# A change to a kernel

A Trainium2 kernel in raw Bass. Each change is traced through the code before it is run; then its result is given, and at the end why.

## The inputs

The reference program's inputs, by name, type and shape:

~~~text
L0_attn_inputs: float32 [4, 2048, 256]
L0_attn_rotation_params: float32 [16, 16]
L0_attn_entangle_params: float32 [16, 16]
L0_ffn_W_r: float32 [256, 256]
L0_ffn_W_k: float32 [256, 256]
L0_ffn_W_v: float32 [256, 256]
L0_ffn_mu_r: float32 [256]
L0_ffn_mu_k: float32 [256]
L1_attn_wq: float32 [256, 256]
L1_attn_wk: float32 [256, 256]
L1_attn_wv: float32 [256, 256]
L1_attn_w1: float32 [1024, 256]
L1_attn_b1: float32 [1024]
L1_attn_w2: float32 [256, 1024]
L1_attn_b2: float32 [256]
L1_attn_g1: float32 [256]
L1_attn_be1: float32 [256]
L1_attn_g2: float32 [256]
L1_attn_be2: float32 [256]
L1_ffn_w_gate: int32 [768, 256]
L1_ffn_w_up: int32 [768, 256]
L1_ffn_w_down: int32 [256, 768]
~~~

## The kernel

This version passes the check below. Parts that the changes do not touch are left out, as marked.

~~~python
import concourse.bass as bass
from concourse import mybir
from concourse.alu_op_type import AluOpType as ALU
from contextlib import ExitStack
F32, FP16, I32 = mybir.dt.float32, mybir.dt.float16, mybir.dt.int32
ACT = mybir.ActivationFunctionType
AX = mybir.AxisListType
P = 128
B, T, C = 4, 2048, 256
EPS = 1e-5
H, D = 16, 16
NHD = B * H
BB = T // P
NB = B * BB
BANK = 512
QC = T // BANK
GH = P // D
GROUPS = NHD // GH
# ... lines 19 to 21 left out
ROUNDS = QC
ROUND_AT, GENERAL_AT = 8, 8
PARTS = 3
STRIP = 64
PARTS_MAX = 2
BIAS = 2 * D
LAST = 3 * D
COPIES = (0, STRIP)
OPERAND_SCALE, LOW_SCALE, MAX_SCALE = 2.0 ** 2, 2.0 ** 11, 2.0 ** 15
TINY = 1e-30
SAFE = 75.0
PROBS = 4
XBUFS = 2
QUARTERS = 4
NORM_AT = ROUNDS
UNITS = [[0], [1]] + [[g, g + 1] for g in range(2, GROUPS, 2)]
# ... lines 38 to 42 left out
CB = T // N
K4 = N // P
KC = C // P
F1, F2 = 1024, 768
M1, M2 = F1 // P, F2 // P
HG, DG = 4, 32
# ... lines 49 to 54 left out
FLOAT_WEIGHTS = (("wr", KC, C), ("wk", KC, C), ("wv", KC, C), ("aq", KC, C), ("akv", KC, 2 * C), ("w1", KC, F1), ("w2", M1, C),
                 ("mu_r", 1, KC), ("mu_k", 1, KC), ("b1", 1, M1))
INT_WEIGHTS = (("wg", KC, F2), ("wu", KC, F2), ("wd", M2, C))
ROWS = ("b2", "g1", "be1", "g2", "be2")
FLOAT_COLS = sum(k * n for _, k, n in FLOAT_WEIGHTS)
INT_COLS = sum(k * n for _, k, n in INT_WEIGHTS)
# ... lines 61 to 96 left out
class Chain:
    def __init__(self, eng, sem, base=0):
        self.eng, self.sem, self.base, self.n = eng, sem, base, 0
    def done(self, ins):
        ins.then_inc(self.sem, 1)
        self.n += 1
    def wait(self):
        self.eng.wait_ge(self.sem, self.base + self.n)
    def link(self, ins):
        self.done(ins)
        self.wait()
# ... lines 108 to 112 left out
def softmax_attention(nc, x_in, rot, ent, floats, ints, rows, weight_mem, row_mem, narrow, ident, heads_out, W, x2_dram, n2_dram, q_dram, kv_sums, layer_sem):
    with ExitStack() as ctx:
        sb = lambda n, s, d=F32: ctx.enter_context(nc.sbuf_tensor(n, s, d))
        sem = lambda n: ctx.enter_context(nc.semaphore(n))
        xs = sb("xs", [P, XBUFS * BB, C])
        result = sb("result", [P, 2, BB, D])
        identb = sb("identb", [P, P], FP16)
        neghalf = sb("neghalf", [P, BB])
        rot_row, ent_row = sb("rot_row", [P, C]), sb("ent_row", [P, C])
        width, root, inverse_root = sb("width", [P, KC]), sb("root", [P, KC]), sb("inverse_root", [P, KC])
        rot_col, ent_col = sb("rot_col", [P, KC]), sb("ent_col", [P, KC])
        q_factor, k_factor = sb("q_factor", [P, KC]), sb("k_factor", [P, KC])
        stats, mv, ve, rstd = sb("stats", [P, BB, 6]), sb("mv", [P, BB, 2]), sb("ve", [P, BB]), sb("rstd", [P, BB])
# ... lines 126 to 131 stand in the diff
        qk = sb("qk", [P, 2, BANK])
        parts = sb("parts", [P, 2 * PARTS, BANK], FP16)
        qT = [sb(f"qT{i}", [P, T], FP16) for i in range(2)]
        kT = [sb(f"kT{i}", [P, T], FP16) for i in range(2)]
        vals = [sb(f"vals{i}", [P, BB, 32]) for i in range(2)]
        sums = sb("sums", [P, BANK])
        recip = sb("recip", [P, QC, QC])
        chunk_max, neg_max = sb("chunk_max", [P, BB, QC]), sb("neg_max", [P, BB])
        max_split = sb("max_split", [P, BB, P], FP16)
# ... lines 141 to 153 left out
        split_dram = nc.dram_tensor("split_dram", [GROUPS, 2 * PARTS, P, T], FP16, kind="Internal").ap()
        ps = ctx.enter_context(nc.psum_tensor("ps", [P, 8, BANK], F32))
        SCORES = [ps[:, 2 * s:2 * s + 2, :].rearrange("p a n -> p (a n)") for s in range(SLOTS)]
        ACC = ps[:, 6, :]
# ... lines 158 to 164 stand in the diff
        split_stored = sem("split_stored")
        bound_step, bound_ready, widest_ready, flags_ready = sem("bound_step"), sem("bound_ready"), sem("widest_ready"), sem("flags_ready")
        qk_loaded = [sem(f"qk_loaded{i}") for i in range(2)]
        bias_clear, vals_ready, operands_ready = sem("bias_clear"), sem("vals_ready"), sem("operands_ready")
        scores_ready, exps_done, probs_free = sem("scores_ready"), sem("exps_done"), sem("probs_free")
        acc_free, sums_ready, result_full, recip_ready, result_read = (sem(n) for n in ("acc_free", "sums_ready", "result_full", "recip_ready", "result_read"))
        max_full, max_free, max_ready, max_step = sem("max_full"), sem("max_free"), sem("max_ready"), sem("max_step")
        heads_stored = [sem(f"heads_stored{i}") for i in range(2)]
        waited = sem("waited")
        fr_step, fr_full, fr_read = sem("fr_step"), sem("fr_full"), sem("fr_read")
        def norm_here(group, e):
            return (group // KC + 1) * QUARTERS + e - NORM_AT if group % KC == 0 and group // KC + 1 < B and NORM_AT <= e < NORM_AT + QUARTERS else None
        def bounds_here(group, e):
            for unit in UNITS[1:]:
                at = group - unit[0] + 1, e - ROUNDS
# ... lines 180 to 182 left out
        def parts_of(group, r):
            return probs[:, r, :].bitcast(FP16)[:, 0:2 * PARTS * BANK].rearrange("p (s n) -> p s n", s=2 * PARTS) if group == 0 else parts[:, :, :]
        MAX_USES = BB * QC + 2
# ... lines 186 to 211 stand in the diff
                    sp.wait_ge(scores_ready, (head - 1) * HALVES)
                src = split_dram[bass.ds(group, 1), :, e * D:(e + 1) * D, :].rearrange("g s p t -> (g s) p t")
                for at in COPIES:
                    sp.dma_start(qT[buf][at:at + 2 * D, :], src[0:2]).then_inc(qk_loaded[buf], 16)
# ... lines 216 to 221 stand in the diff
                for stored in heads_stored:
                    sp.wait_ge(stored, 16 * (c // CB + 1) * H // 2)
                if c > 0:
# ... lines 225 to 240 left out
                    sp.wait_ge(layer_sem("q_done"), c - 1)
                    sp.dma_start(q_dram[c - 2], flat(fr_q)).then_inc(layer_sem("q_stored"), 16)
            def store_result(head, buf):
# ... lines 244 to 257 stand in the diff
                    if e + 1 < GH:
                        load_operands(head + 1, group, e + 1)
                    elif not last:
# ... lines 261 to 266 stand in the diff
                        store_round(group + 1, e)
                    if e == 1 and group % KC == 0 and XBUFS <= group // KC + 1 < B:
                        load_x(group // KC + 1)
                    for step in steps_in(head, ROUND_AT, BB):
# ... lines 271 to 281 left out
        def _(pool):
            pool.memset(neghalf[:, :], -0.5).then_inc(pool_init, 1)
            for m in (ident, identb):
                pool.memset(m[:, :], 0.0).then_inc(pool_init, 1)
            pool.wait_ge(pool_init, 3)
            for m in (ident, identb):
                pool.affine_select(out=m[:, :], in_=m[:, :], compare_op=ALU.not_equal, fill=1.0, base=0,
                                   pattern=[[-1, P]], channel_multiplier=1).then_inc(consts, 1)
            def inverse_std(n):
                blocks = slice(n % QUARTERS * QC, (n % QUARTERS + 1) * QC)
                pool.wait_ge(var_ready, n + 1)
                pool.tensor_tensor(rstd[:, blocks], ve[:, blocks], neghalf[:, blocks], ALU.pow).then_inc(rstd_ready, 1)
# ... lines 294 to 301 stand in the diff
                    if at == here and 0 <= c - lag < EARLY:
                        pool.wait_ge(layer_sem("ve_" + l), c - lag + 1)
                        ve, rstd = (fr_ve_n2, fr_rstd_n2) if l == "n2" else (fr_ve[l], fr_rstd[l])
# ... lines 305 to 310 stand in the diff
                for step in steps_in(head, 0, GENERAL_AT):
                    front(step)
                if norm_here(group, e) is not None:
                    inverse_std(norm_here(group, e))
                if bounds_here(group, e) is not None and bounds_here(group, e)[1]:
                    widest_of(unit_of(bounds_here(group, e)[0] * GH))
                for step in steps_in(head, GENERAL_AT, BB):
# ... lines 318 to 321 left out
        def _(pe):
            pe.wait_ge(consts, 2)
            pe.sem_inc(probs_free, PROBS)
            pe.sem_inc(acc_free, 1)
            pe.sem_inc(max_free, 1)
            pe.sem_inc(result_read, 1)
            def turn_round(group, r):
                pe.wait_ge(round_staged, group * ROUNDS + r + 1)
                for k in range(QC):
                    last = nc.tensor.transpose(TURN[:, k * P:(k + 1) * P], staged[:, k, :], ident[:, :])
                last.then_inc(round_full, 1)
            def half_scores(i, slot, buf):
                j, half = i // 2, i % 2
                for n in range(2):
                    q0 = half * T // 2 + n * BANK
                    rows = slice(COPIES[n], COPIES[n] + STRIP)
                    last = nc.tensor.matmul(SCORES[slot][:, n * BANK:(n + 1) * BANK], kT[buf][rows, j * P:(j + 1) * P],
                                            qT[buf][rows, q0:q0 + BANK], start=True, stop=True)
# ... lines 340 to 346 stand in the diff
                    for c in range(QC):
                        pe.wait_ge(max_free, head * MAX_USES + k * QC + c + 1)
                        nc.tensor.matmul(TURN, qT[buf][:, bass.ds(k * P, P)], kT[buf][:, c * BANK:(c + 1) * BANK],
                                         start=True, stop=True).then_inc(max_full, 1)
                pe.wait_ge(max_ready, head + 1)
                for r in range(2):
                    pe.wait_ge(max_free, head * MAX_USES + BB * QC + r + 1)
                    for k in range(BB // 2):
                        last = nc.tensor.transpose(TURNB[:, k * P:(k + 1) * P], max_split[:, r * BB // 2 + k, :], identb[:, :])
                    last.then_inc(max_full, 1)
# ... lines 357 to 363 stand in the diff
                turn_round(0, r)
            pe.wait_ge(round_read, ROUNDS)
            def first_scores(general):
                if general:
                    general_scores(0, 0, 0)
                else:
                    pe.sem_inc(max_full, MAX_USES)
# ... lines 371 to 375 left out
            def tok_out(dst, x, blk, w, k):
                return nc.tensor.matmul(dst, x[:, k, blk * P:(blk + 1) * P], w[:, k, :], start=(k == 0), stop=(k == KC - 1))
            def front(step, part, head, rounds):
# ... lines 379 to 386 left out
                half = TURN.rearrange("p (b n) -> p b n", b=2)[:, part, :]
                if stage in ("turn_n0", "turn_n1", "turn_u0", "turn_u1"):
                    src, ready = (fr_a, layer_sem("n1_done")) if stage[5] == "n" else (fr_u, layer_sem("u_done"))
# ... lines 390 to 396 left out
                if stage in ("mix_r0", "mix_r1"):
                    if part == 0:
                        pe.wait_ge(weights_loaded, 48)
# ... lines 400 to 435 left out
            def key_block(head, j):
                group, e, buf, last = head // GH, head % GH, head % 2, head + 1 == NHD
# ... lines 438 to 456 left out
            def next_scores(head, j):
                group, e, buf, last = head // GH, head % GH, head % 2, head + 1 == NHD
# ... lines 459 to 472 left out
            def second_half(head, general):
                if head + 1 < NHD and not general:
                    pe.sem_inc(max_full, MAX_USES)
# ... lines 476 to 484 left out
                if pieces(head, BB):
                    pe.wait_ge(fr_read, pieces(head, BB))
# ... lines 487 to 501 left out
            for i, unit in enumerate(UNITS):
                pe.wait_ge(flags_ready, i + 1)
                pe.sem_inc(waited, 1)
# ... lines 505 to 511 left out
        def _(act):
            def front(step):
                c, at = step // PERIOD, step % PERIOD
                if at == 7 and 0 <= c < EARLY:
                    act.wait_ge(layer_sem("r_mm"), c + 1)
                    nc.scalar.activation(flat(fr_a), flat(fr_a), ACT.Tanh, scale=0.5).then_inc(layer_sem("r_read"), 1)
                if at == 5 and 0 <= c - 1 < EARLY:
                    act.wait_ge(layer_sem("k_low"), c)
                    nc.scalar.activation(flat(fr_k), flat(fr_k), ACT.Exp).then_inc(layer_sem("k_exp_done"), 1)
# ... lines 521 to 526 stand in the diff
                    if half == 0:
                        for step in steps_in(group * GH + at // HALVES, j, j + 1):
                            front(step)
                    j = at // 2
                    if half == 0:
                        act.wait_ge(probs_free, group * GH * BB + j + 1)
                    act.wait_ge(scores_ready, group * GH * HALVES + at + 1)
                    nc.scalar.activation(probs[:, j % PROBS, half * T // 2:(half + 1) * T // 2], SCORES[slot_of(at)], ACT.Exp,
                                         scale=OPERAND_SCALE ** -2).then_inc(exps_done, 1)
        @block.vector
# ... lines 537 to 590 stand in the diff
                    ins = V.tensor_scalar(qk[:, i, :], TURN, factor[:, group % KC:group % KC + 1], None, ALU.mult)
                ins.then_inc(round_read, 1)
                dve.wait_ge(round_read, group * ROUNDS + r + 1)
                high, low, high_down = out[:, 0:PARTS + 1:PARTS, :], out[:, 1:2 * PARTS:PARTS + 1, :], out[:, 2:PARTS + 2:2, :]
                ch.link(V.tensor_copy(high, qk[:, :, :]))
                V.tensor_scalar(high_down, high, 1 / LOW_SCALE, None, ALU.mult)
                ch.link(V.tensor_tensor(qk[:, :, :], qk[:, :, :], high, ALU.subtract))
                ch.link(V.tensor_scalar(low, qk[:, :, :], LOW_SCALE, None, ALU.mult))
                dve.sem_inc(parts_ready, 1)
            def bounds(group, last):
                unit = unit_of(group * GH)
                first = (group - UNITS[unit][0]) * GH
                ch = Chain(dve, bound_step, group * 6 + unit)
                for at in range(0, GH, GH // 2):
                    heads = slice(first + at, first + at + GH // 2)
# ... lines 606 to 609 left out
                if last:
                    V.tensor_reduce(widest[:, 0, :], bound[:, 0:first + GH, :].rearrange("p h k -> p (h k)"), AX.X, ALU.max).then_inc(bound_ready, 1)
                    dve.wait_ge(widest_ready, unit + 1)
                    ch.link(V.tensor_scalar(flags[:, unit:unit + 1], widest[:, 1, :], SAFE, None, ALU.is_gt))
                    dve.sem_inc(flags_ready, 1)
            def weights_of_group(group, at):
                first = group % KC * GH * D + at * D
                w = rot_row[:, first:first + GH // 2 * D]
                return w.rearrange("p (h d) -> p h d", h=GH // 2).unsqueeze(2).broadcast_to([P, GH // 2, BB, D])
            def prepare(head, group, e, general):
                buf = e % 2
# ... lines 621 to 626 left out
                else:
                    dve.sem_inc(bias_clear, 1)
                V.tensor_copy(vals[buf][:, :, 0:D], xs[:, bass.ds(group // KC % XBUFS * BB, BB), bass.ds(group % KC * P + e * D, D)]).then_inc(vals_ready, 1)
                if general:
                    with dve.Fori(0, BB) as k:
                        for c in range(QC):
                            dve.wait_ge(max_full, head * MAX_USES + k * QC + c + 1)
                            V.tensor_reduce(chunk_max[:, bass.ds(k, 1), c], TURN, AX.X, ALU.max).then_inc(max_free, 1)
                    dve.wait_ge(max_free, head * MAX_USES + BB * QC + 1)
# ... lines 636 to 640 left out
                    ch.wait()
                    for at in COPIES:
                        ch.done(V.scalar_tensor_tensor(cut(at, 1), neg_max[:, :], 1 / (len(COPIES) * MAX_SCALE), cut(at, 0), ALU.mult, ALU.subtract))
                    ch.wait()
                    dve.sem_inc(max_ready, 1)
                    dve.wait_ge(bias_clear, head + 1)
                    for r in range(2):
                        dve.wait_ge(max_full, head * MAX_USES + BB * QC + r + 1)
# ... lines 649 to 652 left out
                    dve.sem_inc(waited, 1)
                else:
                    dve.sem_inc(max_free, MAX_USES)
                    dve.sem_inc(max_ready, 1)
                    dve.sem_inc(max_step, MAX_STEPS)
                dve.wait_ge(bias_clear, head + 1)
                dve.wait_ge(vals_ready, head + 1)
                dve.sem_inc(operands_ready, 1)
            def finish(head, group, e):
                dve.wait_ge(probs_free, head * BB + BB + PROBS)
                V.tensor_copy(sums[:, :], ACC).then_inc(sums_ready, 1)
                dve.wait_ge(sums_ready, head + 1)
                dve.sem_inc(acc_free, 1)
                dve.wait_ge(result_full, head + 1)
                turned = TURN.rearrange("p (t c d) -> p t c d", t=QC, c=QC)
                V.reciprocal(recip[:, :, :], turned[:, :, :, D]).then_inc(recip_ready, 1)
                dve.wait_ge(recip_ready, head + 1)
                dst = result[:, e % 2, :, :].rearrange("p (c t) d -> p t c d", c=QC)
                if not (isinstance(head, int) and head < 2):
                    dve.wait_ge(heads_stored[e % 2], (group * (GH // 2) + e // 2) * 16)
                V.tensor_tensor(dst, turned[:, :, :, 0:D], recip[:, :, :].unsqueeze(3).broadcast_to([P, QC, QC, D]), ALU.mult).then_inc(result_read, 1)
# ... lines 674 to 687 left out
            def front_read(step):
                stage, c = piece_of(step)
                if stage is not None:
# ... lines 691 to 722 left out
                    fch.wait()
                    dve.sem_inc(fr_read, 1)
                    for last, name in (("mix_r1", layer_sem("r_mm")), ("mix_k1", layer_sem("k_act_done")), ("turn_u1", layer_sem("uT_done")), ("k1", layer_sem("k_low")), ("v1", layer_sem("v_read")), ("q1", layer_sem("q_low"))):
                        if stage == last:
                            dve.sem_inc(name, 1)
            def front_chain(step):
# ... lines 729 to 731 left out
                if at == 1 and 0 <= c < EARLY:
# ... lines 733 to 736 left out
                    fch.wait()
# ... lines 738 to 740 left out
                    fch.wait()
                    dve.sem_inc(layer_sem("mixed"), 1)
# ... lines 743 to 748 left out
                if at == 11 and 0 <= c < EARLY:
                    fch.link(front_apply("f", blk(fr_a), blk(fr_a), c))
                    fch.link(V.tensor_tensor(flat(fr_x), flat(fr_x), flat(fr_a), ALU.add))
                    dve.sem_inc(layer_sem("x2_done"), 1)
                    front_stats("x2", blk(fr_x), c)
                if at == 11 and 0 <= c - 1 < EARLY:
                    dve.wait_ge(layer_sem("k_exp_done"), c)
                    fch.link(V.tensor_tensor(flat(fr_k), flat(fr_k), flat(fr_q), ALU.add))
                    dve.sem_inc(layer_sem("k_feat_done"), 1)
                if at == 12 and 0 <= c < EARLY:
                    fch.link(front_apply("x2", blk(fr_a), blk(fr_x), c))
                    dve.sem_inc(layer_sem("n2_done"), 1)
# ... lines 761 to 763 left out
                if at == 13 and 0 <= c < EARLY:
# ... lines 765 to 769 left out
                    dve.sem_inc(layer_sem("u_done"), 1)
                if at == 17 and 0 <= c - 1 < EARLY:
                    dve.wait_ge(layer_sem("q_exp_done"), c)
                    fch.link(V.tensor_tensor(flat(fr_q), flat(fr_q), flat(fr_k), ALU.add))
                    dve.sem_inc(layer_sem("q_done"), 1)
# ... lines 775 to 783 left out
                    fch.link(V.tensor_tensor(fr_x[:, :, :].rearrange("p k (h d) -> p k h d", h=H), fr_x[:, :, :].rearrange("p k (h d) -> p k h d", h=H),
                                             fr_attn.rearrange("p h k d -> p k h d"), ALU.add))
                    front_stats("x1", blk(fr_x), n)
# ... lines 787 to 796 stand in the diff
                last_group = group + 1 == GROUPS
                turning = e < ROUNDS and not last_group
                if turning:
                    stage_round(group + 1, e)
# ... lines 801 to 803 left out
                if turning:
                    read_round(group + 1, e)
                if head == FRONT_FIRST - 1:
                    dve.wait_ge(weights_loaded, 48)
                    for i, mu in enumerate(("mu_r", "mu_k")):
                        fch.done(V.tensor_scalar(one_minus_mu[:, i, :], W[mu][:, 0, :], -1.0, 1.0, ALU.mult, ALU.add))
                    fch.done(V.memset(fr_n1T[:, :, 0:1], 0.0))
                    fch.done(V.memset(fr_v[:, :, :, P:P + 1], 1.0))
# ... lines 812 to 818 stand in the diff
                    V.tensor_copy(here, here.bitcast(I32)).then_inc(weights_ready, 1)
                    dve.wait_ge(weights_ready, 1)
# ... lines 821 to 824 left out
            def second_half(head, general):
# ... lines 826 to 830 left out
                steps = steps_in(head, GENERAL_AT, BB)
# ... lines 832 to 837 left out
                for step in steps[-1:]:
                    front_chain(step)
# ... lines 840 to 845 stand in the diff
                for head in heads:
                    first_half(head)
# ... lines 848 to 886 left out
def phase_of(streams):
    first, last = set("012"), set("lmabc")
    return "drain" if first.isdisjoint(streams) else "fill" if last.isdisjoint(streams) else "all"
# ... lines 890 to 906 left out
    for first, end, streams in loops():
# ... lines 908 to 912 left out
def later_layers(nc, heads_in, x_in, W, W16, int_weights, narrow, ident, x2_dram, n2_dram, q_dram, kv_sums, sem, out):
    with ExitStack() as ctx:
        sb = lambda n, s, d=F32: ctx.enter_context(nc.sbuf_tensor(n, s, d))
# ... lines 916 to 937 left out
        stats = {l: sb(f"stats_{l}", [P, K4, 6]) for l in norms}
# ... lines 939 to 943 left out
        neghalf = sb("neghalf_k4", [P, K4])
        one_minus_mu = sb("one_minus_mu", [P, 2, KC])
        ps = ctx.enter_context(nc.psum_tensor("layers_ps", [P, 8, BANK], F32))
        banks = lambda a, n: ps[:, a:a + n, :]
        wide = lambda a, n: ps[:, a:a + n, :].rearrange("p a n -> p (a n)")
        blocks = lambda a: ps[:, a:a + 2, :].rearrange("p a (b n) -> p (a b) n", b=2)
# ... lines 950 to 990 left out
        def _(pool):
            for name, count in UNCOUNTED:
                pool.sem_inc(sem(name), count * EARLY)
            pool.memset(neghalf[:, :], -0.5).then_inc(sem("pool_ready"), 1)
            pool.wait_ge(sem("pool_ready"), 1)
            def inverse_std(l):
                def f(c, past):
                    pool.wait_ge(sem("ve_" + l), c + 1)
                    pool.tensor_tensor(rstd[l][:, :], ve[l][:, :], neghalf[:, :], ALU.pow).then_inc(sem("rstd_" + l), 1)
                return f
            def n2(c, past):
                pool.wait_ge(sem("ve_n2"), c + 1)
                pool.tensor_tensor(rstd_n2[:, :], ve_n2[:, :], neghalf[:, :], ALU.pow).then_inc(sem("rstd_n2"), 1)
            def add_b2(c, past):
                pool.wait_ge(sem("x3_done"), c + 1)
                pool.wait_ge(sem("o_normed"), c)
                pool.tensor_tensor(o[:, :, :], x3[:, :, :], W["b2"].unsqueeze(1).broadcast_to([P, K4, C]), ALU.add).then_inc(sem("x3_b2_done"), 1)
# ... lines 1008 to 1011 left out
        def _(pe):
# ... lines 1013 to 1129 left out
            def proj(k):
                def f(c, past):
                    pe.wait_ge(sem("gelu_done"), c * M1 + M1)
                    tok_out(blocks(6)[:, k, :], hT, k, W["w2"], M1).then_inc(sem("proj_mm"), 1)
# ... lines 1134 to 1154 left out
            def down(blk, exact16):
                def f(c, past):
# ... lines 1157 to 1159 left out
                    dst = blocks(4)[:, blk, :]
# ... lines 1161 to 1180 left out
        def _(act):
            A = nc.scalar.activation
            def mix(c, past):
                act.wait_ge(sem("mix_mm"), c + 1)
                act.wait_ge(sem("carried"), c + 1)
                A(n1T[:, :, 1:N + 1], banks(0, 2), ACT.Copy).then_inc(sem("n1T_done"), 1)
            def mix_r(c, past):
                act.wait_ge(sem("r_mm"), c + 1)
                act.wait_ge(sem("x2_done"), c)
                A(flat(r_gate), wide(4, 2), ACT.Tanh, scale=0.5).then_inc(sem("r_read"), 1)
# ... lines 1191 to 1196 left out
            def turn_u(c, past):
                act.wait_ge(sem("uT_mm"), c + 1)
                act.wait_ge(sem("q_mm"), c)
                A(uT[:, :, :], banks(0, 2), ACT.Copy).then_inc(sem("uT_done"), 1)
            def attn_v(c, past):
                act.wait_ge(sem("v2_mm"), c + 1)
                act.wait_ge(sem("kv_mm"), c)
                A(v_ones[:, :, :, 0:P], blocks(4).rearrange("p k (g n) -> p k g n", g=KC), ACT.Copy).then_inc(sem("v_read"), 1)
            def k_exp(c, past):
                act.wait_ge(sem("k_low"), c + 1)
                A(k_feat[:, :, :], k_feat[:, :, :], ACT.Exp).then_inc(sem("k_exp_done"), 1)
            def q_exp(c, past):
                act.wait_ge(sem("q_low"), c + 1)
                A(q[:, :, :], q[:, :, :], ACT.Exp).then_inc(sem("q_exp_done"), 1)
            def turn_y(c, past):
                act.wait_ge(sem("yT_mm"), c + 1)
                act.wait_ge(sem("fc_mm"), c * M1)
                A(yT[:, :, :], banks(0, 2), ACT.Copy).then_inc(sem("yT_done"), 1)
            def fc(half):
                def f(c, past):
                    if half == 0:
                        act.wait_ge(sem("proj_mm"), c * K4)
                    for i in range(half * M1 // 2, (half + 1) * M1 // 2):
                        act.wait_ge(sem("fc_mm"), c * M1 + i + 1)
                        A(hT[:, i, :], ps[:, 6 + i % 2, :], ACT.Gelu, bias=W["b1"][:, 0, i:i + 1]).then_inc(sem("gelu_done"), 1)
                return f
            def turn_n4(exact16):
                def f(c, past):
                    act.wait_ge(sem("nT_mm"), c + 1)
                    act.wait_ge(sem("up_mm"), c * M2)
                    if exact16:
                        A(n4T16[:, 0, :, :], banks(0, 2), ACT.Copy, scale=NORM_SCALE).then_inc(sem("n4_high"), 1)
# ... lines 1229 to 1268 left out
        def _(dve):
            V = nc.vector
            setup = Chain(dve, sem("setup"))
# ... lines 1272 to 1282 left out
            def norm_stats(l, src, c, eps=EPS):
                ch = Chain(dve, sem("stats_" + l), c * 2)
                for k in range(K4):
                    ins = V.bn_stats(stats[l][:, k, :], src(k))
                ch.link(ins)
                dve.sem_inc(sem("waited"), 1)
                for k in range(K4):
                    ins = V.bn_aggr(mv[l][:, k, :], stats[l][:, k, :])
                ch.link(ins)
                V.tensor_scalar(ve[l][:, :], mv[l][:, :, 1], eps, None, ALU.add).then_inc(sem("ve_" + l), 1)
            def norm_apply(l, dst, src, c):
                dve.wait_ge(sem("rstd_" + l), c + 1)
                for k in range(K4):
                    ins = V.tensor_scalar(dst(k), src(k), mv[l][:, k, 0:1], rstd[l][:, k:k + 1], ALU.subtract, ALU.mult)
                return ins
# ... lines 1298 to 1378 left out
            def diag(c, past):
                dve.wait_ge(sem("msg_mm"), c * K4)
                for h in range(HG):
                    rows = slice(h * DG, (h + 1) * DG)
                    src = kv_sums[rows, bass.ds(c // CB, 1), :].rearrange("p a (g n) -> p (a g) n", g=KC)
# ... lines 1384 to 1435 left out
            def up(m, exact16):
                def f(c, past):
# ... lines 1438 to 1441 left out
                    dst = gate[:, m % 2, :] if exact16 else gated[:, m, :]
# ... lines 1443 to 1475 left out
def transformer(nc, x, rot, ent, floats, ints, rows, out):
    with ExitStack() as ctx:
        sb = lambda n, s: ctx.enter_context(nc.sbuf_tensor(n, s, F32))
# ... lines 1479 to 1483 left out
        weight_mem = sb("weight_mem", [P, FLOAT_COLS + INT_COLS])
        row_mem = sb("row_mem", [P, len(ROWS), C])
        ident = sb("ident", [P, P])
# ... lines 1487 to 1489 left out
        W, at = {}, 0
# ... lines 1491 to 1496 left out
        W16, at = {"all": int_weights.bitcast(FP16)[:, 0:INT_COLS]}, 0
# ... lines 1498 to 1529 left out
~~~

## The check

Each version is built for the chip and then run in the instruction-level simulator with its race detector on. The run must end, and the outputs must be finite and agree with the reference within bounds. A version can fail by a data race, a semaphore race, a deadlock, NaN or inf, wrong values, a read of memory that it has not written, or a refusal by the build. The simulator fills memory that was never written with NaN and refuses most reads of bytes that still belong to an earlier tile.

## Change 1, to the kernel above

~~~diff
--- before.py
+++ after.py
@@ -126,6 +126,7 @@
         weighted = sb("weighted", [P, GH // 2, BB, D])
         bound, widest = sb("bound", [P, 2 * GH, BB]), sb("widest", [P, 2, 1])
         flags = sb("flags", [P, len(UNITS)], I32)
+        warm = sb("warm", [P, 1])
         widest_weight = sb("widest_weight", [P, 2])
         probs = sb("probs", [P, PROBS, T])
         staged = sb("staged", [P, QC, P])
@@ -158,7 +159,8 @@
         TURN = ps[:, 7, :]
         TURNB = TURN.bitcast(FP16)
         rot_loaded, weights_loaded, weights_ready, widest_weight_ready = sem("rot_loaded"), sem("weights_loaded"), sem("weights_ready"), sem("widest_weight_ready")
-        x_loaded = [sem(f"x_loaded{b}") for b in range(B)]
+        x_loaded, x_first = sem("x_loaded"), [sem(f"x_first{part}") for part in range(3)]
+        X_PARTS = (slice(0, QC), slice(QC, 2 * QC), slice(2 * QC, BB))
         pool_init, consts, setup_step, root_ready = sem("pool_init"), sem("consts"), sem("setup_step"), sem("root_ready")
         var_ready, rstd_ready, normed, norm_step = sem("var_ready"), sem("rstd_ready"), sem("normed"), sem("norm_step")
         round_staged, round_full, round_read, split_step, parts_ready = (sem(n) for n in ("round_staged", "round_full", "round_read", "split_step", "parts_ready"))
@@ -186,26 +188,35 @@
         MAX_STEPS = 5
         SPLIT_STEPS = 3
         LOADS = len(COPIES) * 4 * 16
-        WIDTH_READY = 1 + 4 * len(COPIES) + 2 + 3
+        CLEARED = 4 * len(COPIES)
+        WIDTH_READY = CLEARED + 2 + 1 + 2 + 3
+        CONSTANTS = 3 + 2 * len(COPIES)
+        operands_loads = lambda group, e: (group * (GH // 2) + e // 2 + 1) * LOADS + (0 if e % 2 else (ROUNDS - 1) * LOADS)
         block = ctx.enter_context(nc.Block())
         @block.sync
         def _(sp):
-            for dst, src in ((rot_row, rot), (ent_row, ent)):
-                sp.dma_start(dst[:, :], src.rearrange("h d -> (h d)").partition_broadcast(P)).then_inc(rot_loaded, 16)
-            for dst, src in ((rot_col, rot), (ent_col, ent)):
-                for half in range(KC):
-                    sp.dma_start(dst[:, half:half + 1], src[half * GH:(half + 1) * GH, :].rearrange("h d -> (h d)").unsqueeze(1)).then_inc(rot_loaded, 16)
+            for blocks, loaded in zip(X_PARTS, x_first):
+                sp.dma_start(xs[:, blocks, :], x_in[0].rearrange("(k p) c -> p k c", p=P)[:, blocks, :]).then_inc(loaded, 16)
             def load_x(b):
                 if b >= XBUFS:
                     sp.wait_ge(vals_ready, (b - XBUFS + 1) * H)
-                sp.dma_start(xs[:, b % XBUFS * BB:(b % XBUFS + 1) * BB, :], x_in[b].rearrange("(k p) c -> p k c", p=P)).then_inc(x_loaded[b], 16)
+                sp.dma_start(xs[:, b % XBUFS * BB:(b % XBUFS + 1) * BB, :], x_in[b].rearrange("(k p) c -> p k c", p=P)).then_inc(x_loaded, 16)
             def store_round(group, r):
                 sp.wait_ge(parts_ready, group * ROUNDS + r + 1)
                 sp.dma_start(split_dram[bass.ds(group, 1), :, :, r * BANK:(r + 1) * BANK].rearrange("g s p t -> p (g s) t"),
                              parts_of(group, r)).then_inc(split_stored, 16)
+            def load_first_operands(r):
+                cols = slice(r * BANK, (r + 1) * BANK)
+                src = split_dram[0, :, 0:D, cols]
+                sp.wait_ge(split_stored, (r + 1) * 16)
+                sp.sem_inc(waited, 1)
+                sp.dma_start(qT[0][0:2 * D, cols], src[0:2]).then_inc(qk_loaded[0], 16)
+                sp.dma_start(qT[0][LAST:LAST + D, cols], src[2:PARTS]).then_inc(qk_loaded[0], 16)
+                sp.dma_start(kT[0][0:2 * D, cols], src[PARTS:PARTS + 2]).then_inc(qk_loaded[0], 16)
+                sp.dma_start(kT[0][LAST:LAST + D, cols], src[PARTS + 2:2 * PARTS]).then_inc(qk_loaded[0], 16)
             def load_operands(head, group, e):
                 buf = e % 2
-                if e == 0:
+                if e == 0 and group > 0:
                     sp.wait_ge(split_stored, (group + 1) * ROUNDS * 16)
                     sp.sem_inc(waited, 1)
                 if not (isinstance(head, int) and head < 2):
@@ -216,6 +227,10 @@
                     sp.dma_start(qT[buf][at + LAST:at + LAST + D, :], src[2:PARTS]).then_inc(qk_loaded[buf], 16)
                     sp.dma_start(kT[buf][at:at + 2 * D, :], src[PARTS:PARTS + 2]).then_inc(qk_loaded[buf], 16)
                     sp.dma_start(kT[buf][at + LAST:at + LAST + D, :], src[PARTS + 2:2 * PARTS]).then_inc(qk_loaded[buf], 16)
+            def load_weights():
+                sp.dma_start(weight_mem[:, 0:FLOAT_COLS], floats).then_inc(weights_loaded, 16)
+                sp.dma_start(weight_mem[:, FLOAT_COLS:].bitcast(I32), ints).then_inc(weights_loaded, 16)
+                sp.dma_start(row_mem[:, :, :].rearrange("p a c -> p (a c)"), rows.partition_broadcast(P)).then_inc(weights_loaded, 16)
             heads_v = heads_out.rearrange("(b h) p (q n) -> b q p h n", b=B, q=CB)
             x_v = x_in.rearrange("b (q k p) c -> (b q) p k c", q=CB, p=P)
             def load_front(c):
@@ -244,14 +259,13 @@
                 sp.wait_ge(result_read, head + 2)
                 sp.dma_start(heads_out[bass.ds(head, 1)].rearrange("a p n -> p (a n)"),
                              result[:, buf, :, :].rearrange("p k d -> p (k d)")).then_inc(heads_stored[buf], 16)
-            for b in range(XBUFS):
+            for b in range(1, XBUFS):
                 load_x(b)
             for r in range(ROUNDS):
                 store_round(0, r)
-            load_operands(0, 0, 0)
-            sp.dma_start(weight_mem[:, 0:FLOAT_COLS], floats).then_inc(weights_loaded, 16)
-            sp.dma_start(weight_mem[:, FLOAT_COLS:].bitcast(I32), ints).then_inc(weights_loaded, 16)
-            sp.dma_start(row_mem[:, :, :].rearrange("p a c -> p (a c)"), rows.partition_broadcast(P)).then_inc(weights_loaded, 16)
+                if r > 0:
+                    load_first_operands(r - 1)
+            load_first_operands(ROUNDS - 1)
             def group_of_heads(group, last):
                 for e in range(GH):
                     head = group * GH + e
@@ -261,6 +275,8 @@
                         load_operands(head + 1, group + 1, 0)
                     if not (isinstance(head, int) and head == 0):
                         store_result(head - 1, (e + 1) % 2)
+                    if head == 1:
+                        load_weights()
                     for step in steps_in(head, 0, ROUND_AT):
                         front(step)
                     if e < ROUNDS and not last:
@@ -294,8 +310,6 @@
             def widest_of(unit):
                 pool.wait_ge(bound_ready, unit + 1)
                 pool.partition_all_reduce(widest[:, 1, :], widest[:, 0, :], P, bass.bass_isa.ReduceOp.max).then_inc(widest_ready, 1)
-            pool.wait_ge(setup_step, WIDTH_READY)
-            pool.tensor_tensor(inverse_root[:, :], width[:, :], neghalf[:, 0:KC], ALU.pow).then_inc(root_ready, 1)
             def front(step):
                 c, at = step // PERIOD, step % PERIOD
                 for here, lag, l in ((10, 0, "f"), (11, 0, "x2"), (12, 0, "n2"), (IN0, -1, "attn"), (IN1, -1, "x1")):
@@ -305,6 +319,9 @@
                         pool.tensor_tensor(rstd[:, :], ve[:, :], neghalf[:, 0:K4], ALU.pow).then_inc(layer_sem("rstd_" + l), 1)
             for quarter in range(QUARTERS):
                 inverse_std(quarter)
+                if quarter == 0:
+                    pool.wait_ge(setup_step, WIDTH_READY)
+                    pool.tensor_tensor(inverse_root[:, :], width[:, :], neghalf[:, 0:KC], ALU.pow).then_inc(root_ready, 1)
             widest_of(0)
             for head in range(NHD):
                 group, e = head // GH, head % GH
@@ -340,7 +357,7 @@
                 last.then_inc(scores_ready, 1)
             def general_scores(head, group, e):
                 buf = e % 2
-                pe.wait_ge(qk_loaded[buf], (group * (GH // 2) + e // 2 + 1) * LOADS)
+                pe.wait_ge(qk_loaded[buf], operands_loads(group, e))
                 pe.wait_ge(bias_clear, head + 1)
                 pe.sem_inc(waited, 1)
                 with pe.Fori(0, BB) as k:
@@ -357,7 +374,7 @@
                 pe.wait_ge(max_free, (head + 1) * MAX_USES + 1)
             def operands(head, group, e):
                 pe.wait_ge(operands_ready, head + 1)
-                pe.wait_ge(qk_loaded[e % 2], (group * (GH // 2) + e // 2 + 1) * LOADS)
+                pe.wait_ge(qk_loaded[e % 2], operands_loads(group, e))
             for r in range(ROUNDS):
                 if r > 0:
                     pe.wait_ge(round_read, r)
@@ -521,6 +538,30 @@
                 if at == 16 and 0 <= c - 1 < EARLY:
                     act.wait_ge(layer_sem("q_low"), c)
                     nc.scalar.activation(flat(fr_q), flat(fr_q), ACT.Exp).then_inc(layer_sem("q_exp_done"), 1)
+            for dst, src in ((rot_col, rot), (ent_col, ent)):
+                for half in range(KC):
+                    act.dma_start(dst[:, half:half + 1], src[half * GH:(half + 1) * GH, :].rearrange("h d -> (h d)").unsqueeze(1)).then_inc(rot_loaded, 16)
+            for dst, src in ((rot_row, rot), (ent_row, ent)):
+                act.dma_start(dst[:, :], src.rearrange("h d -> (h d)").partition_broadcast(P)).then_inc(rot_loaded, 16)
+            act.wait_ge(pool_init, 3)
+            nc.scalar.activation(warm[:, :], neghalf[:, 0:1], ACT.Exp)
+            act.wait_ge(setup_step, CLEARED)
+            for at in COPIES:
+                for t in kT:
+                    nc.scalar.activation(t[at + BIAS:at + BIAS + PARTS_MAX, :].rearrange("p (a n) -> p a n", n=P),
+                                         ident[at + BIAS:at + BIAS + PARTS_MAX, :].unsqueeze(1).broadcast_to([PARTS_MAX, T // P, P]),
+                                         ACT.Copy, scale=0.0, bias=MAX_SCALE).then_inc(pool_init, 1)
+            def load_first_operands(r):
+                cols = slice(r * BANK, (r + 1) * BANK)
+                src = split_dram[0, :, 0:D, cols]
+                act.wait_ge(split_stored, (r + 1) * 16)
+                act.sem_inc(waited, 1)
+                act.dma_start(qT[0][STRIP:STRIP + 2 * D, cols], src[0:2]).then_inc(qk_loaded[0], 16)
+                act.dma_start(qT[0][STRIP + LAST:STRIP + LAST + D, cols], src[2:PARTS]).then_inc(qk_loaded[0], 16)
+                act.dma_start(kT[0][STRIP:STRIP + 2 * D, cols], src[PARTS:PARTS + 2]).then_inc(qk_loaded[0], 16)
+                act.dma_start(kT[0][STRIP + LAST:STRIP + LAST + D, cols], src[PARTS + 2:2 * PARTS]).then_inc(qk_loaded[0], 16)
+            for r in range(ROUNDS):
+                load_first_operands(r)
             for group in range(GROUPS):
                 for at in range(GH * HALVES):
                     j, half = at % HALVES // 2, at % 2
@@ -537,54 +578,57 @@
         def _(dve):
             V = nc.vector
             setup = Chain(dve, setup_step)
-            setup.done(V.memset(max_split[:, :, :], 0.0))
             for at in COPIES:
-                for t in qT + kT:
+                for t in kT + qT:
                     setup.done(V.memset(t[at + BIAS:at + BIAS + D, :], 0.0))
             for t in vals:
                 setup.done(V.memset(t[:, :, :], 0.0))
-            dve.wait_ge(rot_loaded, 16 * (2 + 2 * KC))
-            setup.link(V.scalar_tensor_tensor(rot_col[:, :], rot_col[:, :], D ** -0.5, ent_col[:, :], ALU.mult, ALU.mult))
-            setup.link(V.scalar_tensor_tensor(width[:, :], rot_col[:, :], -1.0, rot_col[:, :], ALU.mult, ALU.max))
-            setup.link(V.tensor_scalar(width[:, :], width[:, :], TINY, None, ALU.max))
-            assert setup.n == WIDTH_READY
-            setup.done(V.scalar_tensor_tensor(rot_row[:, :], rot_row[:, :], D ** -0.5, ent_row[:, :], ALU.mult, ALU.mult))
+            setup.done(V.memset(max_split[:, :, :], 0.0))
+            setup.wait()
             for t in vals:
                 setup.done(V.memset(t[:, :, D:D + 1], 1.0))
-            for at in COPIES:
-                for t in kT:
-                    setup.done(V.memset(t[at + BIAS:at + BIAS + PARTS_MAX, :], MAX_SCALE))
-            dve.wait_ge(root_ready, 1)
-            setup.done(V.reciprocal(root[:, :], inverse_root[:, :]))
-            setup.link(V.scalar_tensor_tensor(k_factor[:, :], rot_col[:, :], OPERAND_SCALE, inverse_root[:, :], ALU.mult, ALU.mult))
-            setup.link(V.tensor_scalar(q_factor[:, :], root[:, :], OPERAND_SCALE, None, ALU.mult))
-            def norm_quarter(n):
+            def width_of_factors():
+                dve.wait_ge(rot_loaded, 16 * (2 + 2 * KC))
+                setup.link(V.scalar_tensor_tensor(rot_col[:, :], rot_col[:, :], D ** -0.5, ent_col[:, :], ALU.mult, ALU.mult))
+                setup.link(V.scalar_tensor_tensor(width[:, :], rot_col[:, :], -1.0, rot_col[:, :], ALU.mult, ALU.max))
+                setup.link(V.tensor_scalar(width[:, :], width[:, :], TINY, None, ALU.max))
+                assert setup.n == WIDTH_READY
+                setup.done(V.scalar_tensor_tensor(rot_row[:, :], rot_row[:, :], D ** -0.5, ent_row[:, :], ALU.mult, ALU.mult))
+            def factors_of_operands():
+                dve.wait_ge(root_ready, 1)
+                setup.done(V.reciprocal(root[:, :], inverse_root[:, :]))
+                setup.link(V.scalar_tensor_tensor(k_factor[:, :], rot_col[:, :], OPERAND_SCALE, inverse_root[:, :], ALU.mult, ALU.mult))
+                setup.link(V.tensor_scalar(q_factor[:, :], root[:, :], OPERAND_SCALE, None, ALU.mult))
+            def norm_stats(n):
                 ch = Chain(dve, norm_step, n * 2)
                 b, first = n // QUARTERS, n % QUARTERS * QC
-                blocks = range(first, first + QC)
-                x = lambda k: xs[:, b % XBUFS * BB + k, :]
-                dve.wait_ge(x_loaded[b], 16)
-                for k in blocks:
-                    ins = V.bn_stats(stats[:, k, :], x(k))
+                if b == 0:
+                    dve.wait_ge(x_first[min(n, 2)], 16)
+                else:
+                    dve.wait_ge(x_loaded, b * 16)
+                for k in range(first, first + QC):
+                    ins = V.bn_stats(stats[:, k, :], xs[:, b % XBUFS * BB + k, :])
                 ch.link(ins)
-                for k in blocks:
+                for k in range(first, first + QC):
                     ins = V.bn_aggr(mv[:, k, :], stats[:, k, :])
                 ch.link(ins)
                 V.tensor_scalar(ve[:, first:first + QC], mv[:, first:first + QC, 1], EPS, None, ALU.add).then_inc(var_ready, 1)
+            def norm_apply(n):
+                b, first = n // QUARTERS, n % QUARTERS * QC
+                x = lambda k: xs[:, b % XBUFS * BB + k, :]
                 dve.wait_ge(rstd_ready, n + 1)
-                for k in blocks:
+                for k in range(first, first + QC):
                     ins = V.tensor_scalar(x(k), x(k), mv[:, k, 0:1], rstd[:, k:k + 1], ALU.subtract, ALU.mult)
                 ins.then_inc(normed, 1)
                 dve.wait_ge(normed, n + 1)
-            def split_round(group, r):
-                stage_round(group, r)
-                read_round(group, r)
             def stage_round(group, r):
                 V.tensor_copy(staged[:, :, :], xs[:, bass.ds(group // KC % XBUFS * BB + r * QC, QC), bass.ds(group % KC * P, P)]).then_inc(round_staged, 1)
-            def read_round(group, r):
+            def read_round(group, r, stage_next=False):
                 ch = Chain(dve, split_step, (group * ROUNDS + r) * SPLIT_STEPS)
                 out = parts_of(group, r)
                 dve.wait_ge(round_full, group * ROUNDS + r + 1)
+                if stage_next:
+                    stage_round(group, r + 1)
                 if group > 0:
                     dve.wait_ge(split_stored, (group * ROUNDS + r) * 16)
                 for i, factor in enumerate((q_factor, k_factor)):
@@ -787,10 +831,19 @@
                 if at == IN2:
                     fch.link(front_apply("x1", blk(fr_a), blk(fr_x), n))
                     dve.sem_inc(layer_sem("n1_done"), 1)
-            for quarter in range(QUARTERS):
-                norm_quarter(quarter)
+            norm_stats(0)
+            width_of_factors()
+            norm_stats(1)
+            norm_apply(0)
+            stage_round(0, 0)
+            norm_stats(2)
+            norm_apply(1)
+            factors_of_operands()
+            norm_stats(3)
+            norm_apply(2)
+            norm_apply(3)
             for r in range(ROUNDS):
-                split_round(0, r)
+                read_round(0, r, r + 1 < ROUNDS)
             bounds(0, True)
             def first_half(head):
                 group, e = head // GH, head % GH
@@ -812,7 +865,8 @@
                     fch.done(V.memset(fr_v[:, :, :, P + 1:P + 2], 0.0))
                     fch.wait()
                 if norm_here(group, e) is not None:
-                    norm_quarter(norm_here(group, e))
+                    norm_stats(norm_here(group, e))
+                    norm_apply(norm_here(group, e))
                 if last_group and e == 1:
                     dve.wait_ge(weights_loaded, 48)
                     here = weight_mem[:, FLOAT_COLS:]
@@ -840,6 +894,7 @@
             def unit_of_heads(unit, general):
                 heads = [group * GH + e for group in unit for e in range(GH)]
                 if heads[0] == 0:
+                    dve.wait_ge(pool_init, CONSTANTS)
                     prepare(0, 0, 0, general)
                 else:
                     second_half(heads[0] - 1, general)
~~~

### Trace

1. The hunks, in diff order.
 - `warm` [P,1] is added in SBUF.
 - `x_loaded` becomes one semaphore; `x_first[0..2]` and `X_PARTS` are new.
 - `CLEARED`, a new `WIDTH_READY`, `CONSTANTS` and `operands_loads` are added. SP loads batch 0 in three parts, the rot/ent loads leave SP, and `load_first_operands` (columns of `split_dram[0]`) is added.
 - `load_weights` moves to head 1.
 - SP's start issues stores with per-round operand loads between them.
 - Pool's `inverse_root` moves after quarter 0.
 - PE's `qk_loaded` targets change.
 - ACT gains the rot/ent DMAs, a warm Exp, four bias-row writes from `ident` into `kT`, and its own `load_first_operands`.
 - DVE setup is reordered, `norm_quarter` is split in two, and `stage_next` is added.
 - DVE waits `pool_init` for `CONSTANTS`.

2. `setup_step` counts. The `kT + qT` memsets number 2 × 4 = 8 = `CLEARED`. Two `vals` memsets give 10, `max_split` 11, the ones 13, and the three links of `width_of_factors` 16. `WIDTH_READY` = 8 + 2 + 1 + 2 + 3 = 16, so the assert holds. DVE increments this semaphore alone and its queue is strict FIFO per the Trainium skill's TensorE page, so 8 means the eight memsets.

3. Norm order and deadlock. DVE runs stats(0), which gives `var_ready` 1, then width to 16, then stats(1), then apply(0), which needs `rstd_ready` 1. Pool does quarter 0 on `var_ready` 1, then waits 16, posts `root_ready`, then takes quarter 1 on `var_ready` 2. `factors_of_operands` needs `root_ready` only after that. Quarter 3 follows stats(3). No cycle. `x_first[min(n, 2)]` maps quarters 0,1,2,3 to blocks 0:4, 4:8, 8:16, 8:16, which cover what is read. `rot_loaded` reaches 6 × 16 = 96 = 16*(2+4).

4. Can `x_loaded`, now shared by batches 1 to 3, be met by two loads in flight? Load 2 waits `vals_ready` 16, which follows head 15's prepare; DVE waited for `x_loaded` 16 at head 4. Load 3 waits `vals_ready` 32, after the wait for 32 at head 20. One load is in flight at a time, so this closes.

5. `qk_loaded[0]`. Each round issues four DMAs on SP and four on ACT: 8 × 16 = 128, four rounds 512. `operands_loads(0,0)` = 128 + 3 × 128 = 512; for e=2 it is 256 + 384 = 640; odd e keeps the old counts. Destination rows 0–31 and 48–63 (plus 64 for the second copy) miss the bias rows 32–47 and 96–111, so the memsets and ACT writes do not overlap them.

6. `stage_next`. For r=0, DVE waits `round_full` 1, so PE's transposes have finished reading `staged`, then writes round 1 into it. PE's `turn_round(0,1)` first waits `round_read` 1 before overwriting TURN. The last trip, r=3, passes False. `norm_apply(3)` precedes the loop, so every staged block is normalised. Sound.

7. New ACT bias writes. Each dst is rows 32:34 or 96:98 of `kT`, viewed as [2, 16, 128]; the source is rows of `ident` broadcast to [2, 16, 128]. Copy with scale 0 and bias 32768 gives 32768, which fits FP16; the start partitions are 32 and 96. The writes follow the DVE zeroing through `act.wait_ge(setup_step, CLEARED)`. They add 4 to `pool_init`, so 3 + 4 = 7 = `CONSTANTS`, and ACT adds only after its own wait for 3, so Pool's wait for 3 is met by Pool's three memsets. DVE waits 7 before `prepare(0, ...)`, hence before `operands_ready`. The destination side closes.

8. The source side: is `ident` quiet while ACT reads it? Pool writes it twice. First `pool.memset(m[:, :], 0.0).then_inc(pool_init, 1)`; then, after `pool.wait_ge(pool_init, 3)`, `pool.affine_select(out=m[:, :], in_=m[:, :], ...)` with `.then_inc(consts, 1)`. The second covers the whole [128,128] tile, rows 32, 33, 96 and 97 included. ACT's waits before reading are `pool_init` 3 and `setup_step` 8. The first value exists before `affine_select` completes, and may be seen before it starts.

9. Can an edge come another way? The eight DVE increments come from memsets at the head of DVE's code, with no wait before them, so they carry nothing from Pool. ACT's start up to the reads is printed: DMAs, the `pool_init` wait, the warm Exp and the `setup_step` wait. None waits `consts`; PE does, but ACT takes nothing from PE there. In the other direction Pool waits nothing from ACT before `affine_select`. The Trainium skill's architecture overview states that engines run in parallel and synchronise only through semaphores. The read of `ident` and Pool's write are therefore unordered on every schedule. Scale 0 hides the value, as both 0 and 1 give 32768, but the access pair remains a data race.

10. The warm Exp reads `neghalf`, memset before `pool_init` 3, and nothing rewrites that tile in the printed lines; `warm` has no reader. Closes.

11. `split_stored`. SP does `store_round(0, 0)`, then `store_round(0, 1)`, then waits `split_stored` 16 and reads columns 0:512. Can store 1's increments help meet 16? For group 0 `parts_of` uses distinct `probs` slots, and DVE's wait on `split_stored` is only under `group > 0`, so both stores can be in flight. The DMA page of the Trainium skill warns that two DMAs sharing one semaphore can fill each other's counts. SP's wait of 16 thus does not prove that round 0 landed; ACT's waits have the same form. The old code waited only for the full total of 64. This is a second fault, a semaphore race, but it comes later, after norm, transposes and splits.

12. `load_weights` at head 1 precedes the readers printed: `FRONT_FIRST - 1` has its value left out, and `last_group` waits 48. No printed cycle.

13. Weighing. The counts, the reordered norm and the staging hold. The unordered read of `ident` against `affine_select` exists on every schedule and sits in setup, ahead of the `split_stored` sharing. The expected first failure is a data race on `ident`, with the semaphore race on `split_stored` behind it.

Verdict before the run: it fails with a data race (chance of passing: 8 in 100).

### Result

The version failed with a data race.

~~~text
RaceCondition: Single-core race (core 0)
READ(ident) without proper synchronization with prior op WRITE(ident) which is Pool instruction #9, but this READ is only synchronized with Pool instructions through #7.
Prior Instruction I-919 :  PL TensorScalarAffineSelect out=[dt.float32@ident_set:[[128, 128], [1, 128]]] in=[R[Pool_val_1065353216_920], dt.float32@ident_set:[[128, 128], [1, 128]]] base=0 pattern=[[-1, 128]] channel_multiplier=1 compare_op=AluOpType.not_equal fill_value=nan  update:S[consts]++1
Current Instruction I-29802 : ACT Activation wait:S[setup_step]>=8 out=[dt.float16@kT0_set+65536:[[2048, 2], [1, 2048]]] in=[dt.float32@ident_set+4096:[[128, 2], [0, 16], [1, 128]], 32768, 0, 0] func=ActivationFunctionType.Copy  update:S[pool_init]++1
~~~

## Trying a fix

Step 8 found it: Pool #9, the `affine_select` on `ident`, raises `consts`, while the ACT read waits only `setup_step` 8 and `pool_init` 3, hence Pool #7. ACT needs `consts` 2, as PE has. Step 11's sharing of `split_stored` is mended too: each store waits for the one before.

~~~diff
--- before.py
+++ after.py
@@ -264,7 +264,5 @@
             for r in range(ROUNDS):
                 store_round(0, r)
-                if r > 0:
-                    load_first_operands(r - 1)
-            load_first_operands(ROUNDS - 1)
+                load_first_operands(r)
             def group_of_heads(group, last):
                 for e in range(GH):
@@ -546,4 +544,5 @@
             act.wait_ge(pool_init, 3)
             nc.scalar.activation(warm[:, :], neghalf[:, 0:1], ACT.Exp)
+            act.wait_ge(consts, 2)
             act.wait_ge(setup_step, CLEARED)
             for at in COPIES:
~~~

Both `affine_select` calls complete before ACT reads `ident`, and Pool needs nothing from ACT for them. SP now waits for store r before issuing store r+1, so each later increment of `split_stored` follows those that SP and ACT counted. DVE does not wait on group 0's stores, so no cycle forms; counts stay 64 and 512. The risk left is an ordering fault in left-out lines around the moved setup or weight loads. Chance of passing: 83 in 100.

The patched version passed the check.

The run confirms that ACT's wait for `consts` 2 cures the fault for the check. It does not test the `split_stored` hunk alone, so that fault is argued from the code and no run shows it, and the patched version was not run on a chip. The hunk gives up an overlap: SP no longer issues store r+1 before store r has landed. The forecast's "DVE does not wait on group 0's stores" holds only for group 0's rounds: group 1's first round waits for `split_stored` 64.

## Why change 1 failed

The deciding rule is that a wait covers only what is ordered before the increments it counts. The Trainium skill's architecture overview supports it: engines synchronise only through semaphores. A count met by a tile's first write therefore says nothing of its second.

Before the change DVE wrote these rows by `V.memset(..., MAX_SCALE)`, which does not read `ident`. By the code, scale 0 and bias `MAX_SCALE` store the same value whether ACT sees 0 or 1.

On a chip. Only the checker objects to this; by the code and the pages no harm to the result on a chip follows (not run).

The trace in hindsight. The verdict before the run was right. Steps 8 and 9 decided it. Step 7 cleared the destination and left the source, where the fault lay.

The second fault of step 11 was not reached by the failing run. An increment that a wait did not count is safe when it is ordered after the wait or after the increments that the wait counted. In the failing version store 1's increment was ordered after neither. In the patched version SP waits for each store's full count before it issues the next, so both SP's and ACT's waits are covered. Step 12 rested on left-out lines, among them the value of `FRONT_FIRST`.

To carry over. When an engine newly reads a constant that another engine fills in two writes, check that some wait orders the read after the last write and not only after the first, even where a scale of zero discards the value.
